# A change to a kernel

A Trainium2 kernel in raw Bass. Each change is traced through the code before it is run; then its result is given, and at the end why.

## The inputs

From the reference program:

~~~python
kernel_name = 'mk_xattn_ffn_d2_seqx_r8_f9e1e2'
~~~

The reference program's inputs, by name, type and shape:

~~~text
x: float32 [8, 128, 256]
ctx_2048: float32 [8, 128, 256]
L0_xattn_theta_w: float32 [64, 128]
L0_xattn_theta_b: float32 [64]
L0_xattn_phi_w: float32 [64, 128]
L0_xattn_phi_b: float32 [64]
L0_xattn_g_w: float32 [64, 128]
L0_xattn_g_b: float32 [64]
L0_xattn_ln_gamma: float32 [64, 256]
L0_xattn_ln_beta: float32 [64, 256]
L0_xattn_out_w: float32 [128, 64]
L0_xattn_out_b: float32 [128]
L0_ffn_w_gate: float32 [1024, 256]
L0_ffn_w_up: float32 [1024, 256]
L0_ffn_w_down: float32 [256, 1024]
L1_xattn_Wq: float32 [256, 256]
L1_xattn_bq: float32 [256]
L1_xattn_Wkv: float32 [256, 512]
L1_xattn_bkv: float32 [512]
L1_xattn_Wp: float32 [256, 256]
L1_xattn_bp: float32 [256]
L1_ffn_w1: float32 [1024, 256]
L1_ffn_b1: float32 [1024]
L1_ffn_gamma: float32 [1024]
L1_ffn_beta: float32 [1024]
L1_ffn_w2: float32 [256, 1024]
L1_ffn_b2: float32 [256]
~~~

## The kernel

This version passes the check below. Parts that the changes do not touch are left out, as marked.

~~~python
from contextlib import ExitStack
import numpy as np
import concourse.bass as bass
from concourse import mybir
ALU = mybir.AluOpType
ACT = mybir.ActivationFunctionType
AX = mybir.AxisListType
# ... lines 8 to 13 stand in the diff
D = 256
F = 1024
FC = F // P
L = 64
H = 16
HD = D // H
NK = T * P
SLOT = 64
# ... lines 22 to 39 stand in the diff
THPH_BANK = (0, 2, 6, 4)
G_BANK = (1, 3, 7, 5)
K_BANK = (4, 3, 4, 3)
K_TR_BANK = (5, 5, 7, 5, 7, 5, 7, 5)
GATE_BANKS = (4, 5, 0, 1)
UP_BANKS = (6, 7, 2, 3)
ROWS = ["bq", "bk", "bp", "b2"]
WIDE_ROWS = ["b1", "gamma", "beta"]
# ... lines 48 to 55 stand in the diff
        def sb(name, shape, dt=F32):
            return stack.enter_context(nc.sbuf_tensor(name, shape, dt))
        def sem(name):
            return stack.enter_context(nc.semaphore(name))
        xs = sb("xs", [P, T, D])
        cx = sb("cx", [P, T, D])
        xc = sb("xc", [P, T, D])
        x1 = sb("x1", [P, T, D])
        xn = sb("xn", [P, T, D])
        x2, x3 = xc, xs
        attw = sb("attw", [P, 3 * L])
        outw = sb("outw", [P, P])
        gb = sb("gb", [P, 2, D])
# ... lines 69 to 74 stand in the diff
        mhalf = sb("mhalf", [P, T])
        row = sb("row", [P, len(ROWS) * D])
        rowv = {n: row[:, D * i:D * i + D] for i, n in enumerate(ROWS)}
        wqs = sb("wqs", [P, 2, D])
        wkvs = sb("wkvs", [P, 2, 2 * D])
        wps = sb("wps", [P, 2, D])
        stage = sb("stage", [P, 2, 2 * F])
        tern = sb("tern", [P, 5, 2 * F], BF16)
# ... lines 83 to 88 left out
        ve = sb("ve", [P, 4, T])
        rstd = sb("rstd", [P, 4, T])
        small = sb("small", [P, 24, T])
        am, amr, sd, fac, ymx, ycl, yrc, yqs, ydq, nmr = (small[:, i, :] for i in range(10))
        fsum, fneg, fsq, fvar, frs, fnrs = (small[:, i, :] for i in range(10, 16))
        ra = sb("ra", [P, 9 * 1024])
        prob = ra[:, 4096:6144].rearrange("p (b n) -> p b n", b=2)
# ... lines 96 to 102 stand in the diff
        vi = rb[:, 4096:5120].bitcast(I16).rearrange("p (c n) -> p c n", c=2)
        vb = rb[:, 5120:6144].bitcast(BF16).rearrange("p (c n) -> p c n", c=2)
        kb = rb[:, 6144:6656]
        ki = rb[:, 6656:6912].bitcast(I16)
        kh = rb[:, 7168:7680]
        kr1 = rb[:, 7680:8192]
        k3 = [rb[:, 8192 + 1024 * b:9216 + 1024 * b].bitcast(BF16) for b in range(2)]
        thph = rb[:, 10240:12288].rearrange("p (j n) -> p j n", j=NP)
        inter = rb[:, 0:8192].rearrange("p (v c n) -> p v c n", v=2, c=FC)
        mixed = rb[:, 8192:12288].rearrange("p (c n) -> p c n", c=FC)
# ... lines 113 to 120 stand in the diff
        oT = rb[:, 7168:7680].rearrange("p (b c n) -> p b c n", b=2, c=2)
        wide = rb[:, 4096:7168]
        rowv.update({n: wide[:, F * i:F * i + F] for i, n in enumerate(WIDE_ROWS)})
        hw = [ra[:, F * t:F * t + F] for t in range(T)]
        squares = rb[:, 0:512].bitcast(BF16)
        xq4 = stage[:, 0, 0:F].bitcast(BF16).rearrange("p (j n) -> p j n", j=NP)
        xqi = sb("xqi", [P, 2, 2 * D], I16)
# ... lines 128 to 144 left out
        ka = sb("ka", [P, 2 * H])
        ks = sb("ks", [P, 2 * H])
        kr = sb("kr", [P, 2 * H])
        sq = sb("sq", [P, T, H])
        va = sb("va", [P, 3, 2])
        nm = sb("nm", [P, 3])
        eb = sb("eb", [P, 3])
        es = sb("es", [P, 2, H])
        er = sb("er", [P, H])
        ps = stack.enter_context(nc.psum_tensor("ps", [P, 8 * 512], F32))
        def bank(b, n=1):
# ... lines 156 to 161 stand in the diff
                                                    ("ld_att", "ld_const", "ld_row", "ld_kvw", "ld_qpw"))
        ld_wide, ld_ident = sem("ld_wide"), sem("ld_ident")
        ld_w = [sem(f"ld_w{i}") for i in range(5)]
        out_done = sem("out_done")
        const_set = sem("const_set")
        idb_set = sem("idb_set")
        xc_set = sem("xc_set")
        dve_link = sem("dve_link")
        pool_link = sem("pool_link")
        ln_stats, ln_rstd, ln_out = sem("ln_stats"), sem("ln_rstd"), sem("ln_out")
        w_abs, w_tot, w_scale, w_int, w_tern = (sem(n) for n in ("w_abs", "w_tot", "w_scale", "w_int", "w_tern"))
        a_thph, a_g, a_thph_sb, a_g_sb = sem("a_thph"), sem("a_g"), sem("a_thph_sb"), sem("a_g_sb")
        a_sc, a_max, a_exp, a_norm, a_pT, a_pT_act, a_pT_dve = (
            sem(n) for n in ("a_sc", "a_max", "a_exp", "a_norm", "a_pT", "a_pT_act", "a_pT_dve"))
        a_tx, a_tx_sb, a_mom, a_avg, a_var, a_rstd, a_h, a_w, a_x1 = (
            sem(n) for n in ("a_tx", "a_tx_sb", "a_mom", "a_avg", "a_var", "a_rstd", "a_h", "a_w", "a_x1"))
        c_t, c_t_sb, k_ps, k_hat, k_hi, k_three, k_tr, k_tr_sb = (
            sem(n) for n in ("c_t", "c_t_sb", "k_ps", "k_hat", "k_hi", "k_three", "k_tr", "k_tr_sb"))
        k_zero = sem("k_zero")
        v_ps, v_sb, v_q, v_tr, v_tr_sb = (sem(n) for n in ("v_ps", "v_sb", "v_q", "v_tr", "v_tr_sb"))
        tok_max, tok_inv, tok_int, xq_done, xq_tr, xq_tr_sb = (
            sem(n) for n in ("tok_max", "tok_inv", "tok_int", "xq_done", "xq_tr", "xq_tr_sb"))
        d_diag, sb_ps, sb_done = sem("d_diag"), sem("sb_ps"), sem("sb_done")
        gu_ps, g_scaled, g_silu, gu_out, mix_sum, mix_dif = (
            sem(n) for n in ("gu_ps", "g_scaled", "g_silu", "gu_out", "mix_sum", "mix_dif"))
        y_ps, y_scale, y_int, y_bf, y_tr, y_tr_sb, dn_ps, x2_done = (
            sem(n) for n in ("y_ps", "y_scale", "y_int", "y_bf", "y_tr", "y_tr_sb", "dn_ps", "x2_done"))
        q_pad = [sem(f"q_pad{b}") for b in range(2)]
        qz_zero = sem("qz_zero")
# ... lines 191 to 198 stand in the diff
            sem(n) for n in ("f_ps", "f_h", "f_gelu", "f_mean", "f_sq", "f_rstd", "f_norm", "f_gamma", "f_scale",
                             "f_int", "f_bf", "f_tr", "f_tr_sb", "f_dn", "f_out", "x3b"))
        f_sd = sem("f_sd")
        wp_set = sem("wp_set")
        x_d = x.rearrange("b p d -> p b d")
        c_d = ctx_in.rearrange("b p d -> p b d")
        o_d = out.rearrange("b p d -> p b d")
# ... lines 206 to 220 left out
        def _(sp):
# ... lines 222 to 229 left out
            sp.dma_start(wps[:, :, :], wp).then_inc(ld_qpw, 16)
# ... lines 231 to 234 left out
            for t in range(T):
# ... lines 236 to 239 left out
                if t >= 2:
                    sp.wait_ge(s_ps, H * (t - 1))
# ... lines 242 to 249 left out
        def _(pool):
# ... lines 251 to 255 left out
            def rsqrt(src, tmp, dst, n, done):
                link(nc.gpsimd.tensor_scalar(tmp, src, EPS, 1.0, ALU.add, ALU.mult))
# ... lines 258 to 268 left out
            for j in range(NP):
                pool.wait_ge(ld_x[j], 16)
                pool.wait_ge(ld_c[j], 16)
                nc.gpsimd.tensor_tensor(pair(xc, j), pair(xs, j), pair(cx, j), ALU.add).then_inc(xc_set, 1)
# ... lines 273 to 275 left out
            def k_parts(j):
                v = k3[j % 2].rearrange("p (a s d) -> p a s d", s=4, d=HD)
                pool.wait_ge(k_hi, j + 1)
                h3 = kh.rearrange("p (a d) -> p a d", d=HD)
                r3 = kr1.rearrange("p (a d) -> p a d", d=HD)
# ... lines 281 to 283 left out
            for b in range(2):
                v = k3[b].rearrange("p (a s d) -> p a s d", s=4, d=HD)
# ... lines 286 to 308 left out
            nc.gpsimd.memset(rb[:, 0:2048], 0.0).then_inc(qz_zero, 1)
            def x2_bp(j):
                pool.wait_ge(x2_done, 2 * j + 2)
                pool.wait_ge(ld_row, 16)
                nc.gpsimd.tensor_tensor(pair(x1, j), pair(x2, j),
                                        rowv["bp"].unsqueeze(1).to_broadcast([P, 2, D]), ALU.add).then_inc(x2b, 1)
# ... lines 315 to 318 left out
            def x3_b2(t):
                pool.wait_ge(x3_done, t + 1)
                nc.gpsimd.tensor_tensor(x1[:, t, :], x3[:, t, :], rowv["b2"], ALU.add).then_inc(x3b, 1)
            for u in range(U):
                t, h = divmod(u, H)
                pool.wait_ge(s_max, u + 1)
                nc.gpsimd.tensor_scalar(eb[:, u % 3:u % 3 + 1], nm[:, u % 3:u % 3 + 1], sq[:, t, h:h + 1],
                                        LN255, ALU.mult, ALU.add).then_inc(s_bias, 1)
                if u == H:
                    x2_bp(NP - 1)
                if projected_at(u - 3) is not None:
                    x3_b2(projected_at(u - 3))
                tl = projected_at(u - 2)
                if tl is not None and tl % 2 == 1:
                    ln(3, tl // 2)
            def f_minus_mean(t):
                pool.wait_ge(f_gelu, t + 1)
                nc.gpsimd.tensor_scalar(fneg[:, t:t + 1], fsum[:, t:t + 1], -1.0 / F, None, ALU.mult).then_inc(f_mean, 1)
            def f_gammas(t):
                pool.wait_ge(f_norm, t + 1)
                pool.wait_ge(ld_wide, 16)
                nc.gpsimd.tensor_tensor(hw[t], hw[t], rowv["gamma"], ALU.mult).then_inc(f_gamma, 1)
            def f_rstds(t):
                pool.wait_ge(f_sq, t + 1)
                c = slice(t, t + 1)
                link(nc.gpsimd.tensor_scalar(fvar[:, c], fsq[:, c], 1.0 / F, EPS, ALU.mult, ALU.add))
                link(nc.gpsimd.tensor_tensor(frs[:, c], fvar[:, c], mhalf[:, 0:1], ALU.pow))
                nc.gpsimd.tensor_tensor(fnrs[:, c], frs[:, c], fneg[:, c], ALU.mult).then_inc(f_rstd, 1)
# ... lines 347 to 356 left out
        @block.scalar
        def _(act):
            A = nc.scalar.activation
            act.dma_start(idf[:, :], ident).then_inc(ld_ident, 16)
            act.dma_start(col[:, :], cols).then_inc(ld_const, 16)
            act.dma_start(gb[:, :, :], gam_bet).then_inc(ld_const, 16)
            act.dma_start(outw[:, :], out_w).then_inc(ld_const, 16)
# ... lines 364 to 370 stand in the diff
                b = bank(THPH_BANK[j])
                A(thph[:, j, 0:D], b[:, 0:D], ACT.Identity, bias=col[:, 0:1])
                A(thph[:, j, D:2 * D], b[:, D:2 * D], ACT.Identity, bias=col[:, 1:2]).then_inc(a_thph_sb, 1)
            def exps(j):
                act.wait_ge(a_max, j + 1)
                if j >= 2:
                    act.wait_ge(a_pT, j - 1)
                for i in range(4):
                    ins = A(prob[:, j % 2, D * i:D * i + D], bank(PAIR_BANK[j], 2)[:, D * i:D * i + D], ACT.Exp,
                            bias=nmax[:, j, i:i + 1], accum_out=psm[:, j, i:i + 1])
                ins.then_inc(a_exp, 1)
            def pT_out(j):
# ... lines 383 to 385 left out
                A(probT[:, j % 2, 0:512], bank(PAIR_BANK[j]), ACT.Copy).then_inc(a_pT_act, 1)
            def tx_out(j):
                act.wait_ge(a_tx, j + 1)
                A(tx[:, j, :], bank(PAIR_BANK[j])[:, 0:D], ACT.Identity,
                  bias=col[:, 2:3]).then_inc(a_tx_sb, 1)
            def w_sums(i):
                act.wait_ge(ld_w[i], 16)
                A(tern[:, i, :], wslot(i), ACT.Abs, accum_out=wsum[:, i:i + 1]).then_inc(w_abs, 1)
            def w_round(i):
# ... lines 395 to 397 left out
                A(wint[:, :], wslot(i), ACT.Identity, scale=wrec[:, i:i + 1]).then_inc(w_int, 1)
            def ctxT_out(j):
                act.wait_ge(c_t, j + 1)
                A(ctxT[:, :, D * j:D * j + D], bank(4 + j % 2).rearrange("p (c n) -> p c n", c=2),
                  ACT.Copy).then_inc(c_t_sb, 1)
            def k_high(j):
# ... lines 404 to 407 left out
                v = k3[j % 2].rearrange("p (a s d) -> p a s d", s=4, d=HD)
                A(v[:, :, 0, :], kh.rearrange("p (a d) -> p a d", d=HD), ACT.Copy).then_inc(k_hi, 1)
            def kT_out(t):
                act.wait_ge(k_tr, t + 1)
                A(kT[:, :, P * t:P * t + P], bank16(K_TR_BANK[t]).rearrange("p (j n) -> p j n", j=H // 2),
                  ACT.Copy).then_inc(k_tr_sb, 1)
            def vT_out(c):
                act.wait_ge(v_ps, c + 1)
                A(vT[:, c, :], bank(4, 2), ACT.Identity, bias=col[:, 4 + c:5 + c]).then_inc(v_sb, 1)
# ... lines 417 to 455 left out
            def sB_out(j):
                act.wait_ge(sb_ps, j + 1)
                A(sB[:, D * j:D * j + D], bank(j % 2)[:, 0:D], ACT.Identity,
                  scale=wmean[:, GATE:GATE + 1]).then_inc(sb_done, 1)
            def silu(n):
# ... lines 461 to 463 left out
                A(sl[:, n % 2, :], gs[:, n % 2, :], ACT.Silu).then_inc(g_silu, 1)
            def y_round(t):
# ... lines 466 to 468 left out
                A(yi[:, t % 2, :], bank(2 * (t % 2), 2), ACT.Identity, scale=yqs[:, t:t + 1]).then_inc(y_int, 1)
# ... lines 470 to 480 left out
            def n_out(j):
                act.wait_ge(n_tr, j + 1)
                A(xn3T[:, :, D * j:D * j + D], bank(6).rearrange("p (c n) -> p c n", c=2),
                  ACT.Copy).then_inc(n_tr_sb, 1)
            def q_copies(j):
# ... lines 486 to 488 left out
                A(q4[j % 2].rearrange("p (a s d) -> p a s d", s=4, d=HD),
                  ki.rearrange("p (a d) -> p a d", d=HD).unsqueeze(2).to_broadcast([P, 2 * H, 4, HD]),
                  ACT.Copy).then_inc(q_four, 1)
            def yT_out(t):
# ... lines 493 to 495 left out
                A(yT[:, t % 2, :], bank16(4), ACT.Copy).then_inc(y_tr_sb, 1)
            def qT_out(t):
                act.wait_ge(q_tr, t + 1)
                A(qT[:, t, :, :], bank16(6).rearrange("p (j n) -> p j n", j=H // 2),
                  ACT.Copy).then_inc(q_tr_sb, 1)
            def o_out(t):
# ... lines 502 to 530 stand in the diff
                if t < T:
                    y_round(t)
                if t >= 1:
                    yT_out(t - 1)
                if t in N_TR:
                    n_out(N_TR[t])
                if t in Q_TR:
# ... lines 538 to 544 left out
            q_copies(2)
            n_out(3)
            attention(0)
            qT_out(4)
            qT_out(5)
            q_copies(3)
            attention(1)
# ... lines 552 to 557 stand in the diff
                act.wait_ge(f_h, t + 1)
                A(hw[t], hw[t], ACT.Gelu, accum_out=fsum[:, t:t + 1]).then_inc(f_gelu, 1)
            def f_squares(t):
                act.wait_ge(f_mean, t + 1)
                if t >= 1:
                    act.wait_ge(f_sq, t)
                A(squares, hw[t], ACT.Square, bias=fneg[:, t:t + 1], accum_out=fsq[:, t:t + 1]).then_inc(f_sq, 1)
            def f_normalise(t):
                act.wait_ge(f_rstd, t + 1)
                A(hw[t], hw[t], ACT.Identity, bias=fnrs[:, t:t + 1], scale=frs[:, t:t + 1]).then_inc(f_norm, 1)
            def f_round(t):
# ... lines 569 to 571 left out
                A(yi[:, t % 2, :], hw[t], ACT.Identity, scale=yrc[:, t:t + 1]).then_inc(f_int, 1)
# ... lines 573 to 587 left out
        def _(dve):
# ... lines 589 to 601 left out
            def ln_apply(stage_i, j, src):
                dve.wait_ge(ln_rstd, NP * stage_i + j + 1)
                for t in (2 * j, 2 * j + 1):
                    ins = V.tensor_scalar(xn[:, t, :], src[:, t, :], mv[:, stage_i, t, 0:1],
                                          rstd[:, stage_i, t:t + 1], ALU.subtract, ALU.mult)
# ... lines 607 to 614 left out
            def a_normalise(j):
                dve.wait_ge(a_exp, j + 1)
                link(V.reciprocal(prc[:, j, :], psm[:, j, :]))
                for i in range(4):
                    pr = prob[:, j % 2, D * i:D * i + D]
                    ins = V.tensor_scalar(pr, pr, prc[:, j, i:i + 1], None, ALU.mult)
# ... lines 621 to 626 left out
            def a_moments(j):
# ... lines 628 to 631 left out
                V.scalar_tensor_tensor(out=mvt[:, j, 1:2], in0=m, scalar=m, in1=mvt[:, j, 1:2],
                                       op0=ALU.mult, op1=ALU.add).then_inc(a_mom, 1)
            def a_variance(j):
# ... lines 635 to 637 left out
                link(V.tensor_tensor(s[:, 2:3], s[:, 0:1], s[:, 0:1], ALU.mult))
                V.tensor_tensor(s[:, 1:2], s[:, 1:2], s[:, 2:3], ALU.subtract).then_inc(a_var, 1)
            def a_affine(j):
# ... lines 641 to 643 left out
                link(V.scalar_tensor_tensor(out=hh[:, j, :], in0=tx[:, j, :], scalar=s[:, 0:1],
                                            in1=gb[:, 0, :], op0=ALU.subtract, op1=ALU.mult))
                link(V.scalar_tensor_tensor(out=tx[:, j, :], in0=hh[:, j, :], scalar=s[:, 3:4],
                                            in1=gb[:, 1, :], op0=ALU.mult, op1=ALU.add))
                V.tensor_scalar(hh[:, j, :], tx[:, j, :], 0.0, None, ALU.max).then_inc(a_h, 1)
            def a_residual(j):
                dve.wait_ge(a_w, j + 1)
                dve.wait_ge(xc_set, j + 1)
                V.scalar_tensor_tensor(out=pair(x1, j), in0=bank(PAIR_BANK[j], 2).rearrange("p (b n) -> p b n", b=2)[:, :, 0:D],
                                       scalar=col[:, 3:4], in1=pair(xc, j), op0=ALU.add,
                                       op1=ALU.add).then_inc(a_x1, 1)
            def quantise_rows(psum, bias, factor, scale, out_i):
                link(V.tensor_tensor(kb.rearrange("p (b n) -> p b n", b=2), psum.rearrange("p (b n) -> p b n", b=2),
                                     bias.unsqueeze(1).to_broadcast([P, 2, D]), ALU.add))
                kb3 = kb.rearrange("p (a d) -> p a d", d=HD)
                link(V.tensor_reduce(ka[:, :], kb3, AX.X, ALU.max, apply_absolute_value=True))
                link(V.tensor_scalar(scale, ka[:, :], factor / 127.0, QMIN, ALU.mult, ALU.max))
                link(V.reciprocal(kr[:, :], scale))
                if factor != 1.0:
                    link(V.tensor_scalar(kr[:, :], kr[:, :], factor, None, ALU.mult))
                return V.tensor_tensor(out_i.rearrange("p (a d) -> p a d", d=HD), kb3,
                                       kr[:, :].unsqueeze(2).to_broadcast([P, 2 * H, HD]), ALU.mult)
            def k_quant(j):
# ... lines 667 to 671 left out
                V.tensor_tensor(kh.rearrange("p (a d) -> p a d", d=HD), ki.rearrange("p (a d) -> p a d", d=HD),
                                ks[:, :].unsqueeze(2).to_broadcast([P, 2 * H, HD]), ALU.mult).then_inc(k_hat, 1)
            def v_quant(c):
                dve.wait_ge(v_sb, c + 1)
                link(V.tensor_reduce(va[:, 0, c:c + 1], vT[:, c, :], AX.X, ALU.max, apply_absolute_value=True))
                link(V.tensor_scalar(va[:, 1, c:c + 1], va[:, 0, c:c + 1], 1.0 / 127.0, QMIN, ALU.mult, ALU.max))
                link(V.reciprocal(va[:, 2, c:c + 1], va[:, 1, c:c + 1]))
                link(V.tensor_scalar(vi[:, c, :], vT[:, c, :], va[:, 2, c:c + 1], None, ALU.mult))
                V.tensor_scalar(vb[:, c, :], vi[:, c, :], 127.0, -127.0, ALU.min, ALU.max).then_inc(v_q, 1)
            def v_out(c):
                dve.wait_ge(v_tr, c + 1)
                V.tensor_copy(vq[:, :, P * c:P * c + P],
                              bank16(5).rearrange("p (t n) -> p t n", t=T)).then_inc(v_tr_sb, 1)
            def w_scales(i):
                dve.wait_ge(w_tot, i + 1)
                link(V.tensor_scalar(wmean[:, i:i + 1], bank(2)[:, i:i + 1], 1.0 / (D * F), EPS, ALU.mult, ALU.max))
                V.reciprocal(wrec[:, i:i + 1], wmean[:, i:i + 1]).then_inc(w_scale, 1)
            def w_clip(i):
                dve.wait_ge(w_int, i + 1)
                V.tensor_scalar(tern[:, i, :], wint[:, :], 1.0, -1.0, ALU.min, ALU.max).then_inc(w_tern, 1)
# ... lines 692 to 700 left out
            def token_round(j, n, levels):
# ... lines 702 to 704 left out
                for i in range(2):
                    t = 2 * j + i
                    ins = V.tensor_scalar(xqi[:, n % 2, D * i:D * i + D], xn[:, t, :], amr[:, t:t + 1], levels,
                                          ALU.mult, ALU.mult)
# ... lines 709 to 722 left out
            def token_scales(j):
                tj = slice(2 * j, 2 * j + 2)
                V.tensor_scalar(sd[:, tj], am[:, tj], 1.0 / 128.0, None, ALU.mult)
                link(V.tensor_scalar(fac[:, tj], am[:, tj], wmean[:, UP:UP + 1], 1.0 / (128.0 * 32.0), ALU.mult,
                                     ALU.mult))
                if j >= 1:
                    dve.wait_ge(sb_ps, j)
                for i in range(2):
                    ins = V.tensor_scalar(diag[:, i, :], idf[:, :], sd[:, 2 * j + i:2 * j + i + 1], None, ALU.mult)
                ins.then_inc(d_diag, 1)
            def x1_statistics(j):
                dve.wait_ge(a_x1, j + 1)
                ln_statistics(1, j, x1)
            def x1_tokens(j):
                ln_apply(1, j, x1)
# ... lines 738 to 795 left out
            xqT_out(0, 0, bank16(6)[:, 0:512])
# ... lines 797 to 799 left out
            xqT_out(1, 1, bank16(6)[:, 0:512])
# ... lines 801 to 804 left out
            xqT_out(2, 2, bank16(6)[:, 0:512])
# ... lines 806 to 809 left out
            xqT_out(3, 3, bank16(6)[:, 0:512])
            token_scales(3)
            w_scales(3)
            def g_scale(n):
                hf, c = divmod(n, FC)
# ... lines 815 to 818 left out
                V.tensor_tensor(gs[:, n % 2, :], bank(GATE_BANKS[n % 4]), sB[:, 512 * hf:512 * hf + 512],
                                ALU.mult).then_inc(g_scaled, 1)
            def gu_product(n):
                hf, c = divmod(n, FC)
# ... lines 823 to 826 left out
                V.tensor_tensor(inter[:, hf, c, :], bank(UP_BANKS[n % 4]), sl[:, n % 2, :], ALU.mult).then_inc(gu_out, 1)
            def mix(hf, level):
# ... lines 829 to 835 left out
                V.tensor_tensor(dst[:, :, 0], src[:, :, 0], src[:, :, 1], ALU.add).then_inc(mix_sum, 1)
# ... lines 837 to 848 left out
            def y_scales(t):
# ... lines 850 to 852 left out
                link(V.tensor_scalar(ycl[:, c], ymx[:, c], fac[:, c], EPS, ALU.mult, ALU.max))
                V.tensor_scalar(ydq[:, c], ycl[:, c], wmean[:, DOWN:DOWN + 1], 1.0 / 128.0, ALU.mult, ALU.mult)
                link(V.reciprocal(yrc[:, c], ycl[:, c]))
                V.tensor_scalar(yqs[:, c], yrc[:, c], fac[:, c], 128.0, ALU.mult, ALU.mult).then_inc(y_scale, 1)
# ... lines 857 to 861 left out
            def y_residual(t):
                dve.wait_ge(dn_ps, t + 1)
                V.scalar_tensor_tensor(out=x2[:, t, :], in0=bank(5)[:, 0:D], scalar=ydq[:, t:t + 1],
                                       in1=x1[:, t, :], op0=ALU.mult, op1=ALU.add).then_inc(x2_done, 1)
            def q_quant4(j):
                dve.wait_ge(q_ps, j + 1)
                if j >= 1:
                    dve.wait_ge(q_four, j)
                quantise_rows(bank(7), rowv["bq"], 0.25, sq[:, 2 * j:2 * j + 2, :].rearrange("p t h -> p (t h)"),
                              ki).then_inc(q_int, 1)
# ... lines 872 to 878 stand in the diff
                if t >= 1:
                    dve.wait_ge(o_norm, t)
                V.reciprocal(er[:, :], es[:, t % 2, :]).then_inc(o_inv, 1)
            def o_scale(t):
                dve.wait_ge(s_av, H * t + H)
                dve.wait_ge(o_inv, t + 1)
                V.tensor_tensor(osb[:, t, :].rearrange("p (h d) -> p h d", h=H),
                                bank(7)[:, 0:D].rearrange("p (h d) -> p h d", h=H),
                                er[:, :].unsqueeze(2).to_broadcast([P, H, HD]), ALU.mult).then_inc(o_norm, 1)
# ... lines 888 to 895 stand in the diff
                                ALU.mult).then_inc(f_sd, 1)
            def attention(u):
                if u < U:
                    dve.wait_ge(s_ps, u + 1)
                    if u >= 3:
# ... lines 901 to 912 stand in the diff
                    o_sums((u - SUM_LAG) // H - 1)
                if projected_at(u) is not None:
                    o_residual(projected_at(u))
                for step in range(2, 9):
                    tl = projected_at(u - step)
                    if tl is None or tl % 2 == 0:
                        continue
                    j = tl // 2
                    if step == 2:
                        dve.wait_ge(x3_done, tl + 1)
                        ln_statistics(3, j, x3)
                    if step == 4:
                        ln_apply(3, j, x3)
# ... lines 926 to 953 left out
                    scale_wp()
            y_residual(7)
            x2_statistics(3)
            q_quant4(2)
            ln_apply(2, 3, x2)
            attention(0)
# ... lines 960 to 966 stand in the diff
            dve.wait_ge(ld_wide, 16)
            def f_bias(t):
                dve.wait_ge(f_ps, t + 1)
                dve.wait_ge(f_sd, t // 2 + 1)
                V.scalar_tensor_tensor(out=hw[t], in0=bank(WIDE_BANK[t % 2], 2), scalar=sd[:, t:t + 1],
                                       in1=rowv["b1"], op0=ALU.mult, op1=ALU.add).then_inc(f_h, 1)
            def f_scales(t):
                dve.wait_ge(f_gamma, t + 1)
                link(V.tensor_tensor(hw[t], hw[t], rowv["beta"], ALU.add))
# ... lines 976 to 979 left out
                V.tensor_scalar(fac[:, c], ycl[:, c], wmean[:, W2:W2 + 1], 1.0 / 127.0, ALU.mult, ALU.mult)
                V.tensor_scalar(yrc[:, c], nmr[:, c], 127.0, None, ALU.mult).then_inc(f_scale, 1)
# ... lines 982 to 986 left out
            def fT_out(t):
# ... lines 988 to 990 left out
                V.tensor_copy(yT[:, t % 2, :], bank16(t % 2)).then_inc(f_tr_sb, 1)
            def f_residual(t):
                dve.wait_ge(f_dn, t + 1)
                dve.wait_ge(x3b, t + 1)
                V.scalar_tensor_tensor(out=xn[:, t, :], in0=bank(6 + t % 2)[:, 0:D],
                                       scalar=fac[:, t:t + 1], in1=x1[:, t, :], op0=ALU.mult,
                                       op1=ALU.add).then_inc(f_out, 1)
            f_bias(0)
            for t in range(T + 5):
                if 2 <= t < T:
                    f_bias(t)
                if t == 0:
                    f_bias(1)
                    o_scale(T - 1)
                    xqT_out(2, NP + 2, bank16(TOKEN_BANKS[2])[:, 0:512])
                    o_residual(T - 1)
                    dve.wait_ge(x3_done, T)
                    ln_statistics(3, NP - 1, x3)
                if t == 1:
                    ln_apply(3, NP - 1, x3)
                    quantise_tokens(NP - 1, 127.0, 2 * NP - 1)
                    token_scale(NP - 1)
                if t == 3:
                    xqT_out(NP - 1, 2 * NP - 1, bank16(TOKEN_BANKS[NP - 1])[:, 0:512])
# ... lines 1015 to 1023 left out
        def _(pe):
            M = nc.tensor.matmul
            TR = nc.tensor.transpose
            def project(j):
# ... lines 1028 to 1034 left out
                for i in range(2):
                    M(b[L * i:L * i + L, 0:D], attw[:, 0:L], cx[:, 2 * j + i, :], start=True, stop=True)
                for i in range(2):
                    ins = M(b[L * i:L * i + L, D:2 * D], attw[:, L:2 * L], xn[:, 2 * j + i, :], start=True, stop=True)
                ins.then_inc(a_thph, 1)
            def values1(j):
# ... lines 1041 to 1043 left out
                for i in range(2):
                    for s in range(2):
                        o = (2 * i + s) * L
                        ins = M(g[:, o:o + L], xn[:, 2 * j + i, P * s:P * s + P], attw[:, 2 * L:3 * L],
                                start=True, stop=True)
                ins.then_inc(a_g, 1)
            def scores1(j):
# ... lines 1051 to 1055 left out
                for i in range(2):
                    r = slice(L * i, L * i + L)
                    for s in range(2):
                        o = (2 * i + s) * D
                        ins = M(b[:, o:o + D], thph[r, j, P * s:P * s + P], thph[r, j, D:2 * D], start=True, stop=True)
                ins.then_inc(a_sc, 1)
            def prob_transposes(j):
                pe.wait_ge(a_norm, j + 1)
                b = bank(PAIR_BANK[j], 2)
                for i in range(2):
                    for s in range(2):
                        for c in range(2):
                            o = (2 * i + s) * D + P * c
                            ins = TR(b[:, o:o + P], prob[:, j % 2, (2 * i + c) * D + P * s:(2 * i + c) * D + P * s + P],
                                     idf[:, :])
                ins.then_inc(a_pT, 1)
            def attend1(j):
# ... lines 1073 to 1076 left out
                for i in range(2):
                    for s in range(2):
                        ins = M(b[L * i:L * i + L, :], gsb[:, j, (2 * i + s) * L:(2 * i + s) * L + L],
                                probT[:, j % 2, (2 * i + s) * D:(2 * i + s) * D + D], start=(s == 0), stop=(s == 1))
                ins.then_inc(a_tx, 1)
            def average(j):
                pe.wait_ge(a_mom, j + 1)
                pe.wait_ge(ld_const, 80)
                M(bank(PAIR_BANK[j] + 1)[:, 0:2], half_mean[:, :], mvt[:, j, :], start=True,
                  stop=True).then_inc(a_avg, 1)
            def project_out(j):
                pe.wait_ge(a_h, j + 1)
                for i in range(2):
                    r = slice(L * i, L * i + L)
                    ins = M(bank(PAIR_BANK[j] + i)[:, 0:D], outw[r, :], hh[r, j, :], start=True, stop=True)
                ins.then_inc(a_w, 1)
            def token_transposes(j, n, b):
# ... lines 1094 to 1096 left out
                for c in range(2):
                    for i in range(2):
                        ins = TR(b[:, D * c + P * i:D * c + P * i + P], tokens(n)[:, D * i + P * c:D * i + P * c + P],
                                 idb[:, :])
                ins.then_inc(xq_tr, 1)
            def gate_scale(j):
# ... lines 1103 to 1107 left out
                for i in range(2):
                    ins = M(bank(j % 2)[:, P * i:P * i + P], ones[:, :], diag[:, i, :], start=True, stop=True)
                ins.then_inc(sb_ps, 1)
            def ctx_transposes(j):
# ... lines 1112 to 1115 left out
                for c in range(2):
                    for i in range(2):
                        ins = TR(bank(4 + j % 2)[:, D * c + P * i:D * c + P * i + P], cx[:, 2 * j + i, P * c:P * c + P],
                                 idf[:, :])
                ins.then_inc(c_t, 1)
            def v_project(c):
# ... lines 1122 to 1128 left out
                for hf in range(2):
                    for k in range(2):
                        ins = M(bank(4 + hf), wkvs[:, k, D + P * c:D + P * c + P],
                                ctxT[:, k, 512 * hf:512 * hf + 512], start=(k == 0), stop=(k == 1))
                ins.then_inc(v_ps, 1)
            def v_transposes(c):
                pe.wait_ge(v_q, c + 1)
                pe.wait_ge(v_sb, 2)
                pe.wait_ge(idb_set, 1)
                if c == 1:
                    pe.wait_ge(v_tr_sb, 1)
                for t in range(T):
                    ins = TR(bank16(5)[:, P * t:P * t + P], vb[:, c, P * t:P * t + P], idb[:, :])
                ins.then_inc(v_tr, 1)
            def k_project(j):
                if j == 0:
                    pe.wait_ge(v_sb, 2)
                elif j == 1:
# ... lines 1147 to 1149 left out
                for i in range(2):
                    t = 2 * j + i
                    for k in range(2):
                        ins = M(bank(K_BANK[j])[:, D * i:D * i + D], ctxT[:, k, P * t:P * t + P], wkvs[:, k, 0:D],
                                start=(k == 0), stop=(k == 1))
                ins.then_inc(k_ps, 1)
            def head_transposes(t, src, b, ready, freed, freed_at, done):
# ... lines 1157 to 1160 left out
                for jj in range(H // 2):
                    o = (t % 2) * 1024 + jj * P
                    ins = TR(b[:, jj * P:jj * P + P], src[:, o:o + P], idb[:, :])
                ins.then_inc(done, 1)
            def k_transposes(j):
                for t in (2 * j, 2 * j + 1):
# ... lines 1167 to 1170 left out
                    head_transposes(t, k3[j % 2], bank16(K_TR_BANK[t]), k_three, k_tr_sb, t if t < 3 else t - 1, k_tr)
            def w_total(i):
# ... lines 1173 to 1178 left out
                M(bank(2)[:, i:i + 1], ones[:, :], wsum[:, i:i + 1], start=True, stop=True).then_inc(w_tot, 1)
# ... lines 1180 to 1220 left out
            token_transposes(0, 0, bank16(6)[:, 0:512])
            k_project(3)
            average(3)
            token_transposes(1, 1, bank16(6)[:, 0:512])
# ... lines 1225 to 1227 left out
            token_transposes(2, 2, bank16(6)[:, 0:512])
# ... lines 1229 to 1232 left out
            token_transposes(3, 3, bank16(6)[:, 0:512])
            gate_scale(2)
            gate_scale(3)
            def gate_up(n):
                hf, c = divmod(n, FC)
# ... lines 1238 to 1244 left out
                for w, b in ((GATE, GATE_BANKS), (UP, UP_BANKS)):
                    for k in range(2):
                        ins = M(bank(b[n % 4]), tern[:, w, F * k + P * c:F * k + P * c + P],
                                xqT[:, k, 512 * hf:512 * hf + 512], start=(k == 0), stop=(k == 1))
                ins.then_inc(gu_ps, 1)
            def hadamard(t):
# ... lines 1251 to 1256 left out
                for c in range(FC):
                    ins = M(bank(2 * (t % 2), 2)[:, P * c:P * c + P], mixes[hf][:, c, P * (t % 4):P * (t % 4) + P],
                            h128[:, :], start=True, stop=True)
                ins.then_inc(y_ps, 1)
            def wide_transposes(t, ready, freed, ring, b, done):
# ... lines 1262 to 1264 left out
                for c in range(FC):
                    ins = TR(b[:, P * c:P * c + P], yb[:, t % 2, P * c:P * c + P], idb[:, :])
                ins.then_inc(done, 1)
            def down(t, w, ready, freed, ring, b, done):
# ... lines 1269 to 1271 left out
                for c in range(FC):
                    ins = M(b, yT[:, t % 2, P * c:P * c + P], tern[:, w, D * c:D * c + D], start=(c == 0),
# ... lines 1274 to 1289 left out
            def n_transposes(j):
                pe.wait_ge(ln_out, 2 * NP + j + 1)
                bank_6_read()
                for c in range(2):
                    for i in range(2):
                        ins = TR(bank(6)[:, D * c + P * i:D * c + P * i + P], xn[:, 2 * j + i, P * c:P * c + P],
                                 idf[:, :])
                ins.then_inc(n_tr, 1)
                in_bank_6[0] += 1
            def q_project(j):
# ... lines 1300 to 1303 left out
                for i in range(2):
                    t = 2 * j + i
                    for k in range(2):
                        ins = M(bank(7)[:, D * i:D * i + D], xn3T[:, k, P * t:P * t + P], wqs[:, k, :],
                                start=(k == 0), stop=(k == 1))
                ins.then_inc(q_ps, 1)
            def q_transposes(t):
                bank_6_read()
                head_transposes(t, q4[(t // 2) % 2], bank16(6), q_four, None, 0, q_tr)
                in_bank_6[1] += 1
            def scores(u):
                t, h = divmod(u, H)
# ... lines 1316 to 1319 left out
                if u == 2:
                    pe.wait_ge(y_tr_sb, T)
                    pe.wait_ge(x2_done, T)
                if u >= 3:
                    pe.wait_ge(s_exp, u - 2)
                for hf in range(2):
                    ins = M(bank(2 * (u % 3) + hf), qz[t % 2][:, h // 2, h % 2, :], kT[:, h // 2, 512 * hf:512 * hf + 512],
# ... lines 1327 to 1362 stand in the diff
                    pe.wait_ge(f_h, t - 1)
                for hf in range(2):
                    for k in range(2):
                        ins = M(bank(WIDE_BANK[t % 2] + hf), xqT[:, k, P * t:P * t + P],
                                tern[:, W1, F * k + 512 * hf:F * k + 512 * hf + 512], start=(k == 0), stop=(k == 1))
                ins.then_inc(f_ps, 1)
            for t in range(T + 1):
# ... lines 1370 to 1373 left out
                if t >= 1:
                    if t == 1:
                        pe.wait_ge(w_tern, 3)
                    wide_transposes(t - 1, y_bf, y_tr_sb, 1, bank16(4), y_tr)
# ... lines 1378 to 1388 left out
            for u in range(FIRST):
                scores(u)
            n_transposes(3)
            q_project(3)
            q_transposes(4)
            q_transposes(5)
            scores(3)
            q_transposes(6)
            q_transposes(7)
            scores(4)
# ... lines 1399 to 1416 stand in the diff
                        token_transposes(j, NP + j, bank16(TOKEN_BANKS[j])[:, 0:512])
                if u == U + 3:
                    pe.wait_ge(w_tern, 5)
                    widen(0)
                if u == U + 4:
                    pe.wait_ge(s_exp, U)
# ... lines 1423 to 1429 stand in the diff
                if t == 3:
                    token_transposes(NP - 1, 2 * NP - 1, bank16(TOKEN_BANKS[NP - 1])[:, 0:512])
                if 4 <= t < T + 4:
                    wide_transposes(t - 4, f_bf, f_tr_sb, 2, bank16(t % 2), f_tr)
                if t == 5:
                    pe.wait_ge(xq_tr_sb, 2 * NP)
                if t >= 5:
# ... lines 1437 to 1478 left out
~~~

## The check

Each version is built for the chip and then run in the instruction-level simulator with its race detector on. The run must end, and the outputs must be finite and agree with the reference within bounds. A version can fail by a data race, a semaphore race, a deadlock, NaN or inf, wrong values, a read of memory that it has not written, or a refusal by the build. The simulator fills memory that was never written with NaN and refuses most reads of bytes that still belong to an earlier tile.

## Change 1, to the kernel above

~~~diff
--- before.py
+++ after.py
@@ -8,6 +8,8 @@
 F32 = mybir.dt.float32
 BF16 = mybir.dt.bfloat16
 I16 = mybir.dt.int16
+I32 = mybir.dt.int32
+F16 = mybir.dt.float16
 P = 128
 T = 8
 NP = T // 2
@@ -22,18 +24,22 @@
 EPS = 1e-5
 QMIN = 1e-8
 LN255 = float(np.log(255.0))
-TINY = 2.0 ** -100
+FP16_UNIT = 2.0 ** 24
 U = T * H
-RND_LAG = 2
-MOVE_LAG = 3
-TR_LAG = 5
-AV_LAG = 7
-O_LAG = 5
+MOVE_LAG = 1
+TR_LAG = 3
+AV_LAG = 4
+O_LAG = 4
+AV_PAUSE = 4
+RINGS = 6
 N_STAT, N_APPLY, N_TR, Q_PROJ = {3: 0, 5: 1, 7: 2}, {4: 0, 6: 1, 8: 2}, {5: 0, 7: 1}, {6: 0, 8: 1}
 Q_TR = {7: 0, 8: 1}
 FIRST = 3
 SUM_LAG = 3
-PROJ_LAG = 9
+PROJ_LAG = 7
+O_OUT_LAG = 3
+O_TR_LAG = 5
+O_PROJ_LAG = 6
 TOKEN_BANKS = (0, 1, 6, 7)
 WIDE_BANK = (4, 2)
 PAIR_BANK = (0, 2, 6, 0)
@@ -48,8 +54,26 @@
 def projected_at(u):
     t, r = divmod(u - PROJ_LAG, H)
     return t - 1 if r == 0 and 1 <= t < T else None
-def late(u):
-    return projected_at(u + TR_LAG - 1) is not None
+def boundary_at(u, lag):
+    t, r = divmod(u - lag, H)
+    return t - 1 if r == 0 and 1 <= t < T else None
+def by_vector(w):
+    return w % 3 == 2
+def moved_by_vector(w):
+    return sum(by_vector(i) for i in range(w + 1))
+def moved_by_scalar(w):
+    return w + 1 - moved_by_vector(w)
+def attended_at(u):
+    if u >= U:
+        return [u - AV_LAG]
+    last = H + AV_LAG
+    out = []
+    for w in range(max(0, u - last), u):
+        t, h = divmod(w, H)
+        held = t >= 1 and h < 2 * AV_PAUSE
+        if (H * t + AV_LAG + AV_PAUSE + h // 2 if held else w + AV_LAG) == u:
+            out.append(w)
+    return out
 def build(nc, x, ctx_in, att_w, out_w, gam_bet, cols, ident, hada, blk, rows, wide_rows, w_gate, w_up, w_down,
           wq, wkv, wp, w1, w2, out):
     with ExitStack() as stack:
@@ -69,6 +93,7 @@
         col = sb("col", [P, 6])
         idf = sb("idf", [P, P])
         idb = sb("idb", [P, P], BF16)
+        idh = sb("idh", [P, P], F16)
         h128 = sb("h128", [P, P])
         half_mean = sb("half_mean", [P, P])
         ones = sb("ones", [P, P])
@@ -96,7 +121,7 @@
         probT = ra[:, 6144:8192].rearrange("p (b n) -> p b n", b=2)
         kT = ra[:, 0:4096].bitcast(BF16).rearrange("p (j n) -> p j n", j=H // 2)
         qT = ra[:, 4096:8192].bitcast(BF16).rearrange("p (t j n) -> p t j n", t=T, j=H // 2)
-        vq = ra[:, 8192:9216].bitcast(BF16).rearrange("p (t n) -> p t n", t=T)
+        vq = ra[:, 8192:9216].bitcast(F16).rearrange("p (t n) -> p t n", t=T)
         rb = sb("rb", [P, 12 * 1024])
         ctxT = rb[:, 0:2048].rearrange("p (c n) -> p c n", c=2)
         vT = rb[:, 2048:4096].rearrange("p (c n) -> p c n", c=2)
@@ -113,8 +138,7 @@
         mixes = [ra[:, 4096:8192].rearrange("p (c n) -> p c n", c=FC), mixed]
         xn3T = rb[:, 2048:4096].rearrange("p (c n) -> p c n", c=2)
         esc = [rb[:, 8192 + 512 * b:8704 + 512 * b].bitcast(I16) for b in range(3)]
-        rq = [rb[:, b:b + 512].bitcast(BF16) for b in (9728, 10240, 7680)]
-        rT = [rb[:, 10752 + 512 * b:11264 + 512 * b].bitcast(BF16) for b in range(3)]
+        rT = [tern[:, b // 2, 1024 * (b % 2):1024 * (b % 2) + 1024].bitcast(F16) for b in range(RINGS)]
         q4 = [rb[:, 4096 + 1024 * b:5120 + 1024 * b].bitcast(BF16) for b in range(2)]
         qz = [rb[:, 1024 * b:1024 * b + 1024].bitcast(BF16).rearrange("p (j e n) -> p j e n", e=2, n=P) for b in range(2)]
         osb = rb[:, 2048:4096].rearrange("p (t n) -> p t n", t=T)
@@ -156,6 +180,8 @@
             return ps[:, b * 512:(b + n) * 512]
         def bank16(b):
             return bank(b).bitcast(BF16)
+        def half_bank(b):
+            return bank(b).bitcast(F16)
         ld_x = [sem(f"ld_x{j}") for j in range(NP)]
         ld_c = [sem(f"ld_c{j}") for j in range(NP)]
         ld_att, ld_const, ld_row, ld_kvw, ld_qpw = (sem(n) for n in
@@ -191,8 +217,8 @@
         n_tr, n_tr_sb, q_ps, q_four, q_tr, q_tr_sb = (
             sem(n) for n in ("n_tr", "n_tr_sb", "q_ps", "q_four", "q_tr", "q_tr_sb"))
         q_int = sem("q_int")
-        s_ps, s_max, s_bias, s_exp, s_round, s_tr, s_tr_sb, s_av = (
-            sem(n) for n in ("s_ps", "s_max", "s_bias", "s_exp", "s_round", "s_tr", "s_tr_sb", "s_av"))
+        s_ps, s_max, s_bias, s_exp, s_tr, s_moved_act, s_moved_dve, s_av = (
+            sem(n) for n in ("s_ps", "s_max", "s_bias", "s_exp", "s_tr", "s_moved_act", "s_moved_dve", "s_av"))
         o_inv, o_norm, o_tr, o_tr_sb, p_ps, x3_done, x2b = (
             sem(n) for n in ("o_inv", "o_norm", "o_tr", "o_tr_sb", "p_ps", "x3_done", "x2b"))
         f_ps, f_h, f_gelu, f_mean, f_sq, f_rstd, f_norm, f_gamma, f_scale, f_int, f_bf, f_tr, f_tr_sb, f_dn, f_out, x3b = (
@@ -364,7 +390,8 @@
             act.dma_start(half_mean[:, :], blk).then_inc(ld_const, 16)
             act.dma_start(h128[:, :], hada).then_inc(ld_const, 16)
             act.wait_ge(ld_ident, 16)
-            nc.scalar.activation(idb[:, :], idf[:, :], ACT.Copy).then_inc(idb_set, 1)
+            nc.scalar.activation(idb[:, :], idf[:, :], ACT.Copy)
+            nc.scalar.activation(idh[:, :], idf[:, :], ACT.Copy).then_inc(idb_set, 1)
             def thph_out(j):
                 act.wait_ge(a_thph, j + 1)
                 act.wait_ge(ld_const, 80)
@@ -502,29 +529,27 @@
                 act.wait_ge(o_tr, t + 1)
                 if t >= 2:
                     act.wait_ge(p_ps, t - 1)
-                A(oT[:, t % 2, :, :], bank(7 if t == T - 1 else 6)[:, 0:D].rearrange("p (c n) -> p c n", c=2),
+                A(oT[:, t % 2, :, :], bank(7)[:, D:2 * D].rearrange("p (c n) -> p c n", c=2),
                   ACT.Copy).then_inc(o_tr_sb, 1)
             def move(w):
                 act.wait_ge(s_tr, w + 1)
-                if w >= 3:
-                    act.wait_ge(s_av, w - 2)
-                A(rT[w % 3].bitcast(F32), bank(6), ACT.Copy).then_inc(s_tr_sb, 1)
+                if w >= RINGS:
+                    act.wait_ge(s_av, w - RINGS + 1)
+                A(rT[w % RINGS].bitcast(I32), bank(6).bitcast(I32), ACT.Copy).then_inc(s_moved_act, 1)
             def attention(u):
                 if u < U:
                     t, h = divmod(u, H)
                     act.wait_ge(s_bias, u + 1)
                     if u >= 3:
-                        act.wait_ge(s_round, u - 2)
+                        act.wait_ge(s_tr, u - 2)
                     if h == 0 and t >= 2:
                         act.wait_ge(o_norm, t - 1)
                     A(esc[u % 3], bank(2 * (u % 3), 2), ACT.Exp, bias=eb[:, u % 3:u % 3 + 1], scale=sq[:, t, h:h + 1],
                       accum_out=es[:, t % 2, h:h + 1]).then_inc(s_exp, 1)
-                if late(u - MOVE_LAG - 1):
-                    move(u - MOVE_LAG - 1)
                 w = u - MOVE_LAG
-                if 0 <= w < U and not late(w):
+                if u >= FIRST and w < U and not by_vector(w):
                     move(w)
-                tp = projected_at(w + TR_LAG)
+                tp = boundary_at(u, O_OUT_LAG)
                 if tp is not None:
                     o_out(tp)
             for t in range(T + 1):
@@ -552,6 +577,8 @@
             qT_out(6)
             attention(2)
             qT_out(7)
+            move(0)
+            move(1)
             for u in range(FIRST, U + MOVE_LAG):
                 attention(u)
             def gelu(t):
@@ -872,7 +899,7 @@
             def scale_wp():
                 dve.wait_ge(ld_qpw, 32)
                 for k in range(2):
-                    ins = V.tensor_scalar(wps[:, k, :], wps[:, k, :], va[:, 1, k:k + 1], None, ALU.mult)
+                    ins = V.tensor_scalar(wps[:, k, :], wps[:, k, :], va[:, 1, k:k + 1], FP16_UNIT, ALU.mult, ALU.mult)
                 ins.then_inc(wp_set, 1)
             def o_sums(t):
                 dve.wait_ge(s_exp, H * t + H)
@@ -888,8 +915,12 @@
             def o_residual(t):
                 dve.wait_ge(p_ps, t + 1)
                 dve.wait_ge(x2b, t // 2 + 1)
-                V.tensor_tensor(x3[:, t, :], bank(7 if t == T - 1 else 6)[:, 0:D], x1[:, t, :],
-                                ALU.add).then_inc(x3_done, 1)
+                V.tensor_tensor(x3[:, t, :], bank(7)[:, D:2 * D], x1[:, t, :], ALU.add).then_inc(x3_done, 1)
+            def move(w):
+                dve.wait_ge(s_tr, w + 1)
+                if w >= RINGS:
+                    dve.wait_ge(s_av, w - RINGS + 1)
+                V.tensor_copy(rT[w % RINGS].bitcast(F32), bank(6)).then_inc(s_moved_dve, 1)
             def token_scale(j):
                 tj = slice(2 * j, 2 * j + 2)
                 V.tensor_scalar(sd[:, tj], am[:, tj], wmean[:, W1:W1 + 1], 1.0 / 127.0, ALU.mult,
@@ -901,12 +932,9 @@
                         dve.wait_ge(s_bias, u - 2)
                     V.tensor_reduce(nm[:, u % 3:u % 3 + 1], bank(2 * (u % 3), 2), AX.X, ALU.max,
                                     negate=True).then_inc(s_max, 1)
-                w = u - RND_LAG
-                if 0 <= w < U:
-                    dve.wait_ge(s_exp, w + 1)
-                    if w >= 3:
-                        dve.wait_ge(s_tr, w - 2)
-                    V.tensor_scalar(rq[w % 3], esc[w % 3], 255.0, TINY, ALU.min, ALU.max).then_inc(s_round, 1)
+                w = u - TR_LAG
+                if 0 <= w < U and by_vector(w):
+                    move(w)
                 if u >= H + O_LAG and (u - O_LAG) % H == 0:
                     o_scale((u - O_LAG) // H - 1)
                 if u >= H + SUM_LAG and (u - SUM_LAG) % H == 0:
@@ -960,7 +988,7 @@
             attention(1)
             q_quant4(3)
             attention(2)
-            for u in range(FIRST, U + O_LAG - 1):
+            for u in range(FIRST, U + O_LAG):
                 attention(u)
             for j in (0, 1):
                 xqT_out(j, NP + j, bank16(TOKEN_BANKS[j])[:, 0:512])
@@ -1327,36 +1355,37 @@
                             start=True, stop=True)
                 ins.then_inc(s_ps, 1)
             def moved(u):
-                pe.wait_ge(s_tr_sb, u + 1)
+                if by_vector(u):
+                    pe.wait_ge(s_moved_dve, moved_by_vector(u))
+                else:
+                    pe.wait_ge(s_moved_act, moved_by_scalar(u))
             def round_transposes(u):
-                pe.wait_ge(s_round, u + 1)
-                if projected_at(u + TR_LAG - 1) is not None:
-                    pe.wait_ge(x3_done, projected_at(u + TR_LAG - 1) + 1)
-                elif u >= 1:
+                pe.wait_ge(s_exp, u + 1)
+                if u >= 1:
                     moved(u - 1)
                 for c in range(T):
-                    ins = TR(bank16(6)[:, P * c:P * c + P], rq[u % 3][:, P * c:P * c + P], idb[:, :])
+                    ins = TR(half_bank(6)[:, P * c:P * c + P], esc[u % 3].bitcast(F16)[:, P * c:P * c + P], idh[:, :])
                 ins.then_inc(s_tr, 1)
             def attend(u):
                 t, h = divmod(u, H)
                 moved(u)
                 if h == 0 and t >= 1:
-                    pe.wait_ge(o_norm, t)
+                    pe.wait_ge(x3_done, t)
                 for c in range(T):
-                    ins = M(bank(7)[:, HD * h:HD * h + HD], rT[u % 3][:, P * c:P * c + P],
+                    ins = M(bank(7)[:, HD * h:HD * h + HD], rT[u % RINGS][:, P * c:P * c + P],
                             vq[:, c, HD * h:HD * h + HD], start=(c == 0), stop=(c == T - 1))
                 ins.then_inc(s_av, 1)
             def o_transposes(t):
                 pe.wait_ge(o_norm, t + 1)
                 for c in range(2):
-                    ins = TR(bank(7 if t == T - 1 else 6)[:, P * c:P * c + P], osb[:, t, P * c:P * c + P], idf[:, :])
+                    ins = TR(bank(7)[:, D + P * c:D + P * c + P], osb[:, t, P * c:P * c + P], idf[:, :])
                 ins.then_inc(o_tr, 1)
-            def o_project(t):
-                pe.wait_ge(o_tr_sb, t + 1)
-                for k in range(2):
-                    ins = M(bank(7 if t == T - 1 else 6)[:, 0:D], oT[:, t % 2, k, :], wps[:, k, :], start=(k == 0),
-                            stop=(k == 1))
-                ins.then_inc(p_ps, 1)
+            def o_project(t, k):
+                if k == 0:
+                    pe.wait_ge(o_tr_sb, t + 1)
+                ins = M(bank(7)[:, D:2 * D], oT[:, t % 2, k, :], wps[:, k, :], start=(k == 0), stop=(k == 1))
+                if k == 1:
+                    ins.then_inc(p_ps, 1)
             def widen(t):
                 pe.wait_ge(xq_tr_sb, NP + t // 2 + 1)
                 if t >= 2:
@@ -1399,18 +1428,21 @@
             pe.wait_ge(q_tr_sb, T)
             pe.wait_ge(q_four, NP)
             pe.wait_ge(wp_set, 1)
-            for u in range(TR_LAG, U + AV_LAG):
+            round_transposes(0)
+            round_transposes(1)
+            attend(0)
+            for u in range(TR_LAG + 2, U + AV_LAG):
                 if u < U:
                     scores(u)
-                if projected_at(u - 1) is not None:
-                    o_project(projected_at(u - 1))
-                if 0 <= u - TR_LAG < U:
+                if u - TR_LAG < U:
                     round_transposes(u - TR_LAG)
-                if 0 <= u - AV_LAG < U:
-                    attend(u - AV_LAG)
-                if projected_at(u) is not None:
-                    moved(u - TR_LAG)
-                    o_transposes(projected_at(u))
+                for w in attended_at(u):
+                    attend(w)
+                if boundary_at(u, O_TR_LAG) is not None:
+                    o_transposes(boundary_at(u, O_TR_LAG))
+                for k in range(2):
+                    if boundary_at(u, O_PROJ_LAG + k) is not None:
+                        o_project(boundary_at(u, O_PROJ_LAG + k), k)
                 if u == U + 1:
                     pe.wait_ge(s_exp, U - 1)
                     for j in (0, 1):
@@ -1423,7 +1455,8 @@
                     widen(1)
             token_transposes(2, NP + 2, bank16(TOKEN_BANKS[2])[:, 0:512])
             o_transposes(T - 1)
-            o_project(T - 1)
+            o_project(T - 1, 0)
+            o_project(T - 1, 1)
             for t in range(2, T + 5):
                 if t < T:
                     widen(t)
~~~

### Trace

1. Hunks in order.
- Imports: I32, F16.
- Constants: TINY and RND_LAG go. FP16_UNIT = 2^24, MOVE_LAG 1, TR_LAG 3, AV_LAG 4 (was 7), O_LAG 4, AV_PAUSE 4, RINGS 6, PROJ_LAG 7, O_OUT/O_TR/O_PROJ lags 3/5/6.
- Helpers: boundary_at, by_vector, moved_by_*, attended_at.
- SBUF: new idh; vq becomes F16; rq goes; rT becomes six half slots of tern[0..2].
- Semaphores: s_round and s_tr_sb go; s_moved_act and s_moved_dve come.
- ScalarE: idh copy, I32 move, exp waits on s_tr, o_out reads bank 7 columns D..2D, move(0) and move(1) before the loop.
- VectorE: wps scaled by 2^24, F32 move, x3 residual from bank 7, loop to U + O_LAG.
- TensorE: fp16 transposes into bank 6, attend, o_transposes, split o_project, a new loop range and tail.

2. Data format. `esc` holds int16 n in 0..255, read as F16, so n·2^-24. A packed pair is at most 255·65536 + 255 = 16711935, below 2^24, so the I32 copy through ScalarE's fp32 is exact. The VectorE move copies F32 to F32 without arithmetic; many of those words are fp32 subnormals, and the Trainium skill does not say that this plain copy keeps them. The scale 2^-24 is undone by FP16_UNIT in `wps`. vq holds integers up to 127, exact in fp16. The transpose output has the input's dtype, as required. No build fault is visible.

3. idh: written by the ScalarE instruction that carries idb_set. The idb copy precedes it in the same FIFO, and other passes also signal on the last instruction of a run. Readers on TensorE wait on idb_set in v_transposes. This closes.

4. tern[0..2] as rings: do gate, up or down reads remain? `pe.wait_ge(w_tern, 3)` before the down phase and 5 before widen indicate that W1 and W2 are slots 3 and 4. move(w) waits on `s_tr`, which TensorE increments after its gate, up and down matmuls; the Trainium skill says matmuls start and complete in program order. This closes as far as the printed lines go.

5. Start of attention. TensorE has scores 0..4, then tr(0), tr(1), attend(0). tr(1) waits moved(0), s_moved_act ≥ 1, given by ScalarE's move(0). Loop u = 5: scores(5), tr(2), attended_at(5) = [1]. moved(1) needs s_moved_act ≥ 2, given by move(1). At u = 6, tr(3) needs moved(2), s_moved_dve ≥ 1, given by VectorE move(2) at its u = 5. No block.

6. A tile boundary, t = 1 (base 16). attended_at gives w = 12..15 at u = 16..19, nothing at 20..23, then pairs 16,17 at 24 up to 22,23 at 27, and w = 24 at 28.
 - VectorE o_scale(0) at u = 20 waits s_av 16, met at TensorE u = 19.
 - o_transposes(0) at TensorE u = 21 waits o_norm 1. ScalarE o_out(0) at u = 19 waits o_tr 1; TensorE reaches 21 needing only exp(18), already issued before. It closes.
 - o_project k = 0 at 22 and k = 1 at 23; o_residual(0) at VectorE u = 23; attend(16) waits x3_done 1 at 24. Bank 7 has a single user at a time through these waits.

7. Rings during the pause. move(22) waits s_av 17, given by attend(16) at TensorE u = 24; tr(22) comes at 25 and needs moved(21), which waits s_av 16. No cycle here.

8. Bank 6: tr(u) waits moved(u-1), so a read precedes each overwrite. exp(u) waits s_tr u-2, so esc[u % 3] is not overwritten before tr(u-3) has read it.

9. End of the TensorE loop: `for u in range(TR_LAG + 2, U + AV_LAG):` runs 5..131, with U = 128. attended_at yields 124..127 at 128..131, so all attends are issued. The unchanged body still holds `if u == U + 1:` (129), `if u == U + 3:` with `widen(0)` (131), and `if u == U + 4:` with `pe.wait_ge(s_exp, U)` and `widen(1)` (132). Is 132 reached? The last u is 131. With AV_LAG = 7 the old loop ran to 134. So widen(1) is never emitted; the tail's `for t in range(2, T + 5)` starts with widen(2).

10. Consequence. After the loop f_ps = 1. TensorE proceeds to token_transposes(2), then `o_transposes(T - 1)`, whose first line is `pe.wait_ge(o_norm, t + 1)`, that is o_norm ≥ 8. VectorE supplies the eighth o_norm only in `o_scale(T - 1)`: its attention loop ends at u = 131, and (u - 4) % 16 = 0 next holds at 132. That o_scale stands in the final loop at t = 0, after `f_bias(0)` and `f_bias(1)`. f_bias(1) begins `dve.wait_ge(f_ps, t + 1)`, f_ps ≥ 2. The second f_ps can come only from widen(2), which TensorE issues after o_transposes(7). TensorE waits on VectorE and VectorE on TensorE.

11. Could another instruction break the cycle? f_ps is incremented only in widen and o_norm only in o_scale, by the printed lines. The omitted lines 1437 on lie after the blocked point in TensorE's queue. Even past it, f_ps would total 7 while f_bias(7) asks for 8. The cycle stands on every schedule.

12. Remaining tail: VectorE's last vector move is w = 125 at u = 128; ScalarE's last is w = 127 at u = 128; both ranges cover them. token_transposes(2) into bank 6 follows attend(127), which waited moved(127). No race is seen before the block.

13. Weighing: formats, rings and bank 7 appear ordered, with the subnormal F32 copy as the lesser doubt. The skipped widen(1) is certain and leaves TensorE at o_norm ≥ 8 and VectorE at f_ps ≥ 2. A deadlock is forecast.

Verdict before the run: it deadlocks (chance of passing: 3 in 100).

### Result

The version deadlocked.

~~~text
DeadlockException: Deadlock detected!
simulate(): machine quiescent with 24 timeline(s) still parked — deadlock:
  core 0 I-106: parked on SemWait { wait: SyncWait { sync_type: semaphore, id: 230, ant_name: Some("f_out"), wait_mode: sem_ge_imm, wait_value: Some(1), wait_reg: None }, receive_overhead_ns: 0 }
  core 0 I-1565: parked on SemWait { wait: SyncWait { sync_type: semaphore, id: 211, ant_name: Some("o_tr"), wait_mode: sem_ge_imm, wait_value: Some(8), wait_reg: None }, receive_overhead_ns: 4 }
  core 0 I-3005: parked on SemWait { wait: SyncWait { sync_type: semaphore, id: 216, ant_name: Some("f_ps"), wait_mode: sem_ge_imm, wait_value: Some(2), wait_reg: None }, receive_overhead_ns: 11 }
  core 0 I-546: parked on SemWait { wait: SyncWait { sync_type: semaphore, id: 126, ant_name: Some("ln_stats"), wait_mode: sem_ge_imm, wait_value: Some(16), wait_reg: None }, receive_overhead_ns: 35 }
[cut]
~~~

## Trying a fix

Steps 9 and 10 found it: `f_ps` ≥ 2 at I-3005 is `f_bias(1)` lacking `widen(1)`, and `o_tr` ≥ 8 at I-1565 waits behind it; the message is cut afterwards. A repair must issue `widen(1)` within u ≤ 131, after `widen(0)` and `s_exp` ≥ U.

~~~diff
--- before.py
+++ after.py
@@ -1451,5 +1451,5 @@
                     pe.wait_ge(w_tern, 5)
                     widen(0)
-                if u == U + 4:
+                if u == U + 3:
                     pe.wait_ge(s_exp, U)
                     widen(1)
~~~

At u = 131 `widen(0)` and then `widen(1)` are issued, so `f_ps` reaches 2, `f_bias(1)` passes and `o_scale(T - 1)` can release `o_transposes(T - 1)`. The wait on `s_exp` still guards banks 2 and 3, last read by exp(127), and round_transposes(127) already waited for it. The risk is a fault that the deadlock hid: the subnormal words in the F32 move, or a left-out line. The lanes, counts and banks otherwise appear consistent. Chance of passing: 77 in 100.

The patched version passed the check.

The run confirms that the end of the schedule closes and, for the simulator, the rest of change 1; the patched version was not run on a chip. The patch cures the fault: it restores the missing instructions with the waits they had before change 1, adds no other wait and gives up no part of the change. "must issue `widen(1)` within u ≤ 131" is too narrow: directly after the loop, before `o_transposes(T - 1)`, would serve too.

## Why change 1 failed

The rule comes from the code: a wait cannot pass when the only increments that could satisfy it stand behind that wait, or are never issued. `AV_LAG` sets the loop's upper bound as well as the lag of the attends, and its old value 7 carried the loop to u = 134, past the unchanged test for `U + 4`. The Trainium skill's hang page names unsatisfiable semaphore waits as a cause of hangs, so a chip would hang too (not run).

The trace in hindsight. Steps 9 and 10 decided it, and they hold.

Step 6 is false in "needing only exp(18)": at u = 21 `round_transposes(18)` also needs moved(17), and `o_transposes(0)` also needs o_norm 1; VectorE supplies both at its u = 20, so no cycle follows.

Step 4 rested partly on left-out lines about tern. The doubt of step 2, the F32 copy of subnormal words, is settled for the simulator by the patched version, which keeps that copy; for the chip it stays open.

To carry over. When a constant that a change alters also sets a loop's upper bound, recompute the last index and test every `if u == ...` in the unchanged body against it, since a body placed past the end silently drops its increments.
